# A change to a kernel

A Trainium2 kernel in raw Bass. Each change is traced through the code before it is run; then its result is given, and at the end why.

## The inputs

From the reference program:

~~~python
kernel_name = 'mk_vit_tower_d1_tok_img256_r4_ccaee5'
~~~

The reference program's inputs, by name, type and shape:

~~~text
x: float32 [4, 64, 56, 56]
L0_tok_w1: float32 [192, 64]
L0_tok_b1: float32 [192]
L0_tok_w2: float32 [64, 64]
L0_tok_b2: float32 [64]
L0_tok_pos_emb: float32 [7, 7]
L0_attn_Wq: float32 [64, 64]
L0_attn_Wk: float32 [64, 64]
L0_attn_Wv: float32 [64, 64]
L0_ffn_Wr: float32 [64, 8]
L0_ffn_br: float32 [8]
L0_ffn_W1: float32 [8, 64, 128]
L0_ffn_b1: float32 [8, 128]
L0_ffn_W2: float32 [8, 128, 64]
L0_ffn_b2: float32 [8, 64]
L0_ffn_gamma: float32 [64]
L0_ffn_beta: float32 [64]
~~~

## The kernel

This version passes the check below. Parts that the changes do not touch are left out, as marked.

~~~python
import math
import numpy as np
import concourse.bass as bass
from concourse import mybir
from contextlib import ExitStack
F32 = mybir.dt.float32
F16 = mybir.dt.float16
BF16 = mybir.dt.bfloat16
I32 = mybir.dt.int32
LOW = F16
ALU = mybir.AluOpType
ACT = mybir.ActivationFunctionType
AX = mybir.AxisListType
B, C, HT = 4, 64, 56
WS, NH = 4, 8
WT = WS * WS
NTOK = HT * HT
NW = HT // WS
NPAIR = NW * NW // 2
TILES = -(-NTOK // 128)
UT = 5
UPB = TILES // UT
UNITS = B * UPB
UP = UT * 4
UC = UP * WT
UTOK = UT * 128
HF = UTOK // 2
NE, NF = 8, 128
EPS = 1e-5
RW = HT + 2
RAWW = 6 + HT * RW + 2
KC = 512
NKC = 3
UPRIGHT = 12
REST = NTOK - 128 * UPRIGHT - KC * NKC
CAPACITY = float(math.ceil(B * NTOK * 1.25 / NE))
HEAD_ROWS = 20
C_ID, C_REP, C_HEAD, C_EDGE = 0, 128, 256, 264
C_RANK = C_EDGE + TILES * WT
C_DIAG = C_RANK + NE
C_END = C_DIAG + B
def constants():
    p = np.arange(128)
    c = np.zeros((128, C_END), np.float32)
    c[:, C_ID:C_ID + 128] = np.eye(128)
    m = np.arange(32)
    for j in range(4):
        c[:, C_REP + 32 * j:C_REP + 32 * j + 32] = (p[:, None] // 64 == m[None] // WT) & (p[:, None] % 64 // WT == j) & (p[:, None] % WT == m[None] % WT)
    c[:, C_HEAD:C_HEAD + NH] = p[:, None] % NH == np.arange(NH)[None]
    half = WS // 2
    edge = np.zeros((128, TILES, WT), np.float32)
    for t in range(TILES):
        for q in range(128):
            pair = 4 * t + q // 32
            if pair >= NPAIR:
                continue
            wi, wj = pair // (NW // 2), 2 * (pair % (NW // 2)) + q % 32 // 16
            qi, qj = q % WT // WS, q % WS
            for k in range(WT):
                ki, kj = k // WS, k % WS
                if (wi == NW - 1 and (qi >= half) != (ki >= half)) or (wj == NW - 1 and (qj >= half) != (kj >= half)):
                    edge[q, t, k] = -1e30
    c[:, C_EDGE:C_EDGE + TILES * WT] = edge.reshape(128, -1)
    c[:, C_RANK:C_RANK + NE] = NE - np.arange(NE)[None]
    c[:, C_DIAG:C_DIAG + B] = p[:, None] == np.arange(B)[None]
    return c
W_Q, W_K, W_V, W_O, W_BV, W_B2, W_POS, W_BQ, W_BK = 0, 128, 256, 384, 512, 576, 640, 656, 657
W_END = 658
def vit_tower(nc, x, wts, Wq, Wk, Wv, Wr, br, W1, b1_t, W2, fb2, gamma, beta, cst, out, tok):
    ctx = ExitStack()
    with ctx:
        def sb(name, shape, dt=F32):
            return ctx.enter_context(nc.sbuf_tensor(name, shape, dt))
        def sem(name):
            return ctx.enter_context(nc.semaphore(name))
        two = ctx.enter_context(nc.psum_tensor("banks34", [128, 1024], F32))
        bank = [two[:, 512 * (i - 3):512 * (i - 3) + 512] if i in (3, 4) else ctx.enter_context(nc.psum_tensor(f"bank{i}", [128, 512], F32)) for i in range(8)]
# ... lines 78 to 82 left out
        cs = sb("cs", [128, C_END])
        id16 = sb("id16", [128, 128], F16)
        bias = sb("bias", [128, TILES, WT])
# ... lines 86 to 94 left out
        ident = cs[:, C_ID:C_ID + 128]
        scr = sb("scr", [128, 22300])
        at = [0]
        def cut(n, dt=F32):
            words = n if dt in (F32, I32) else -(-n // 2)
            a = scr[:, at[0]:at[0] + words]
            at[0] += words
            assert at[0] <= 22300, at[0]
            return a if dt == F32 else a.bitcast(dt)
# ... lines 104 to 120 left out
        GROUP = 5
        NP = 2 * GROUP
        GROUPS = TILES // GROUP
        p32 = [cut(UTOK) for _ in range(NP)]
# ... lines 125 to 132 left out
        xt3 = [cut(384) for _ in range(2)]
        hs = [[cut(UTOK) for _ in range(2)] for _ in range(2)]
        y1 = cut(UT * C)
        yo = [cut(UT * C).rearrange("p (t c) -> p t c", c=C) for _ in range(2)]
        y2 = [cut(UT * C) for _ in range(2)]
        w2f = ln_q[:, 0:C]
        wd = cut(NE * (NF + 2 * C)).rearrange("p (e c) -> p e c", e=NE)
        w1d, w2d = wd[:, :, 0:NF], wd[:, :, NF:NF + 2 * C]
        b1d = cut(NE)
        pick = [cut(128) for _ in range(NE)]
        pick1 = [p32[e // 5][:, 128 * (e % 5):128 * (e % 5) + 128] for e in range(NE)]
        gelu1 = cut(1)
        gate = cut(2 * B)
        acc3t = cut(B)
        rt = cut(160)
        cf = cut(2 * B * NE * 2)
        ln_s3 = [ln_s, cut(6 * UT)]
        ln_c3 = [ln_c[:, :], cut(UT * C)]
        w1s = cut(B * 2 * NF).rearrange("p (n f) -> p n f", f=NF)
        w2s = cut(B * 2 * C).rearrange("p (n c) -> p n c", c=C)
        b1s = cut(B * 2)
        b2s = cut(B * C).rearrange("p (b c) -> p b c", c=C)
        wq2, wk2, wv2 = (sb(n, [64, 128]) for n in ("wq2", "wk2", "wv2"))
        an = sb("an", [128, 128])
# ... lines 157 to 162 left out
        ones = sb("ones", [128, 128])
        S = {n: sem(n) for n in (
            "consts_loaded",
            "win_weights_loaded",
            "glob_weights_loaded",
            "expert_weights_loaded",
            "band_ordered",
            "vector_chain",
            "scalar_chain",
# ... lines 172 to 218 left out
            "router_step_tensor",
            "logits_shifted",
            "router_exp_ready",
            "diagonal_ready",
            "diagonal_ready_vector",
            "expert_added",
            "gelu_loaded",
            "first_weights_ready",
            "second_weights_ready",
            "hidden_sums_ready",
            "hidden_ready",
# ... lines 230 to 241 left out
            def __init__(self, eng, name):
                self.eng, self.sem, self.n = eng, S[name], 0
            def __call__(self, ins, lag=0, meanwhile=None):
                self.n += 1
                ins.then_inc(self.sem, 1)
                if meanwhile:
                    meanwhile()
                if self.n > lag:
                    self.eng.wait_ge(self.sem, self.n - lag)
        def halves(ap):
            return ap.rearrange("p (n q) -> p n q", q=WT)
        def bc(ap, shape):
            return ap.to_broadcast(shape)
        def tk(ap, c=C):
            return ap.rearrange("p (t c) -> p t c", c=c)
        def unit_tiles(u):
            return slice(u * UT, u * UT + UT)
        PAIRS = UT * NKC
# ... lines 260 to 293 left out
        WRITES = {"E": 2, "M": 2, "L": 1, "Q": 1, "T": 1, "F": 1, "V": 0}
        WRITE_NS = {"E": 272, "M": 108, "L": 160, "Q": 410, "T": 350, "F": 550}
        READ_NS = {"E": 425, "M": 607, "L": 420, "Q": 900, "T": 450, "F": 1400}
# ... lines 297 to 318 left out
        STAGES = 6
        def unit_of(it, stage):
            u = it - stage
            return u if 0 <= u < UNITS else None
        def bands_needed(u):
            b, s_ = u // UPB, u % UPB
            return NW * b + min(NW, -(-UP * (s_ + 1) // (NW // 2)))
        def band_rows(u):
            s_ = u % UPB
            return list(range(8 * UT * s_ // NW, min(NW, 8 * UT * (s_ + 1) // NW)))
        def band(b, a_):
            return (out[b].rearrange("(a i b j) c -> a b i (j c)", a=NW, i=WS, b=NW)[a_],
                    tok[b].rearrange("(n i j) c -> n i (j c)", i=WS, j=WS)[a_ * NW:(a_ + 1) * NW])
        def out_bank(kind, i, n, part=0):
            return bank[bank_of[kind, i, n, part]]
        SIDES = ((0, 2), (1, 3, 4))
        SIDE_AT = (0, 256)
        def hidden_at(i):
            side = next(z for z in range(2) if i in SIDES[z])
            return SIDE_AT[side] + 128 * SIDES[side].index(i)
        def chosen(n):
            return bank[7 if n == 1 else 1]
        @block.sync
        def _(sp):
            def load_x(b):
                head = HEAD_ROWS if b == 0 else 0
                image = []
                for hf in range(2):
                    off = 4 * (1 - hf)
                    image.append(raw[b % 2][64 * hf:64 * hf + 64, off:off + HT * RW].rearrange("p (r c) -> p r c", c=RW))
                    if head:
                        sp.dma_start(image[hf][:, 0:head, 0:HT], x[b, :, 2:2 + head, :]).then_inc(S["image_head_loaded"], 16)
                for hf, im in enumerate(image):
                    sp.dma_start(im[:, head:HT - 2, 0:HT], x[b, :, 2 + head:HT, :]).then_inc(S[f"image_loaded{b % 2}"], 16)
                    sp.dma_start(im[:, HT - 2:HT, 0:HT], x[b, :, 0:2, :]).then_inc(S[f"image_loaded{b % 2}"], 16)
            sp.dma_start(wt[:, :], wts).then_inc(S["win_weights_loaded"], 16)
            load_x(0)
            load_x(1)
            for d, s in ((wq2, Wq), (wk2, Wk), (wv2, Wv)):
                for hf in range(2):
                    sp.dma_start(d[:, 64 * hf:64 * hf + 64], s).then_inc(S["glob_weights_loaded"], 16)
            sp.dma_start(wr[:, :], Wr).then_inc(S["glob_weights_loaded"], 16)
            sp.dma_start(brr[:, :], br.to_broadcast([B, NE])).then_inc(S["glob_weights_loaded"], 16)
            sp.dma_start(gar[:, :], gamma.to_broadcast([128, C])).then_inc(S["glob_weights_loaded"], 16)
            sp.dma_start(ber[:, :], beta.to_broadcast([128, C])).then_inc(S["glob_weights_loaded"], 16)
            for b in range(2, B):
                sp.wait_ge(S["band_ordered"], NW * (b - 1))
                load_x(b)
            sp.wait_ge(S["window_phase_done"], 1)
            for hf in range(2):
                sp.dma_start(w1d[64 * hf:64 * hf + 64], W1.rearrange("e d f -> d e f")).then_inc(S["expert_weights_loaded"], 16)
            sp.dma_start(w2d[:, :, 0:C], W2.rearrange("e f d -> f e d")).then_inc(S["expert_weights_loaded"], 16)
            sp.dma_start(b1d, b1_t).then_inc(S["expert_weights_loaded"], 16)
            sp.dma_start(w2d[:, :, C:2 * C], fb2.rearrange("(o e) d -> o e d", o=1).to_broadcast([128, NE, C])).then_inc(S["expert_weights_loaded"], 16)
            def bands(u):
                sp.wait_ge(S[f"tokens_out{u % 2}"], 16 * (u // 2 + 1))
                for a_ in band_rows(u)[0::2 if u == UNITS - 1 else 1]:
                    dst, src = band(u // UPB, a_)
                    sp.dma_start(dst, src).then_inc(S["out_stored"], 16)
            for u in range(UNITS):
                sp.wait_ge(S["out_ready"], u + 1)
                dst = tok[u // UPB].rearrange("(t p) c -> p t c", p=128)[:, u % UPB * UT:u % UPB * UT + UT, :]
                sp.dma_start(dst, yo[u % 2]).then_inc(S[f"tokens_out{u % 2}"], 16)
                if u >= 1:
                    bands(u - 1)
            bands(UNITS - 1)
            sp.wait_ge(S["out_stored"], 16 * B * NW)
# ... lines 386 to 388 left out
        def _(g):
# ... lines 390 to 415 left out
            def s_shift(u):
                g.wait_ge(S["scores_max_ready"], 2 * u + 2)
                s = s1.rearrange("p (n k) -> p n k", k=WT)
                g.tensor_tensor(s, s, bc(mx.rearrange("p (n o) -> p n o", o=1), [128, UT * NH, WT]), ALU.subtract).then_inc(S["scores_shifted"], 1)
                g.wait_ge(S["scores_shifted"], u + 1)
            def p_norm(u):
                g.wait_ge(S["win_exp_ready"], 2 * u + 2)
                g.tensor_tensor(pn.rearrange("p (n k) -> p n k", k=WT), pn.rearrange("p (n k) -> p n k", k=WT),
                                bc(rden.rearrange("p (n o) -> p n o", o=1), [128, UT * NH, WT]), ALU.mult).then_inc(S["win_probs_ready"], 1)
                g.wait_ge(S["win_probs_ready"], u + 1)
            def root(n, stats):
                var, y = (stats[:, k * UT:(k + 1) * UT] for k in (3, 4))
                g.wait_ge(S["variance_ready"], n + 1)
                g.tensor_tensor(y, var, nhalf[:, :], ALU.pow).then_inc(S["root_ready"], 1)
# ... lines 430 to 459 left out
            def add_beta(i):
                g.wait_ge(S["expert_input_ready"], i + 1)
                hu = h[:, unit_tiles(i), :]
                ch(g.tensor_tensor(hu, hu, bc(ber[:, :].rearrange("p (o c) -> p o c", o=1), [128, UT, C]), ALU.add))
# ... lines 464 to 471 left out
            def out_rest(u):
# ... lines 473 to 475 left out
                if u >= 2:
                    g.wait_ge(S[f"tokens_out{u % 2}"], 16 * (u // 2))
                g.tensor_tensor(yo[u % 2], y3, h[:, unit_tiles(u), :], ALU.add).then_inc(S["out_ready"], 1)
                g.wait_ge(S["out_ready"], u + 1)
            def add_second_bias(u):
                g.wait_ge(S["expert_input_transposed"], u + 1)
                g.wait_ge(S["second_weights_ready"], 2 * (u // UPB) + 2)
                x3u = x3[:, unit_tiles(u), :]
                g.tensor_tensor(x3u, x3u, bc(b2s[:, u // UPB, :].rearrange("p (o c) -> p o c", o=1), [128, UT, C]), ALU.add).then_inc(S["residual_biased"], 1)
            add_second_bias(0)
            add_second_bias(1)
# ... lines 487 to 494 left out
        def _(a):
# ... lines 496 to 500 left out
            def out_t_copy(u):
                a.wait_ge(S["win_out_transposed"], u + 1)
                if u >= 1:
                    a.wait_ge(S["projection_ready"], u)
                a.activation(ots, bank[7][:, 0:384], ACT.Copy).then_inc(S["win_out_t_copied"], 1)
# ... lines 506 to 513 left out
            def probs_t_copy(u):
                a.wait_ge(S["probs_transposed"], u + 1)
                if u >= 1:
                    a.wait_ge(S["win_out_ready"], u)
                a.activation(pts.rearrange("p n (w k) -> p n w k", k=WT)[:, :, 0::2, :],
                             two[:, 0:UTOK].rearrange("p (n w k) -> p n w k", w=2, k=WT), ACT.Copy).then_inc(S["probs_t_copied"], 1)
            def bias_keys(u):
                a.wait_ge(S["keys_projected"], u + 1)
                if u >= 1:
                    a.wait_ge(S["key_head_masked"], 8 * u)
                a.activation(kk, bank[1][:, 0:UC], ACT.Identity, bias=bkc).then_inc(S["keys_biased"], 1)
            def win_exp(u):
                a.wait_ge(S["scores_shifted"], u + 1)
                if u >= 1:
                    a.wait_ge(S["probs_transposed"], u)
                a.activation(pn, s1, ACT.Exp).then_inc(S["win_exp_ready"], 1)
            def tokens_t_copy(u):
                a.wait_ge(S["tokens_transposed"], u + 1)
                a.activation(xt[:, u * UTOK:(u + 1) * UTOK], bank[2][:, :].bitcast(F16)[:, 0:UTOK], ACT.Copy).then_inc(S["tokens_t_copied"], 1)
            def out_copy(u):
                a.wait_ge(S["win_out_ready"], u + 1)
                if u >= 1:
                    a.wait_ge(S["win_out_transposed"], u)
                a.activation(o[:, 0:UT * C], bank[0][:, 0:UT * C], ACT.Copy).then_inc(S["win_out_picked"], 1)
# ... lines 538 to 554 left out
            def q_high(i, hf):
                if i >= 3 and hf == 0:
                    a.wait_ge(S["energies_ready"], 2 * TILES * (i - 2))
                a.wait_ge(S["job_computed"], job_of["Q", i, hf, 0] + 1)
                a.activation(qh[i % 3][:, HF * hf:HF * hf + HF], out_bank("Q", i, hf)[:, 0:HF], ACT.Copy).then_inc(S["query_high"], 1)
            def unnorm(i):
                a.wait_ge(S["step_added"], (i + 1) * TILES)
                if i >= 1:
                    a.wait_ge(S["job_computed"], job_of["F", i - 1, 0, 0] + 1)
                for hf in range(2):
                    r = slice(64 * hf, 64 * hf + 64)
                    a.activation(un[r, HF * hf:HF * hf + HF], bank[4][r, 0:HF], ACT.Copy).then_inc(S["sums_copied"], 1)
            def exponentials(i, k):
                g = i * TILES + k
                if k == 0 and i >= 1:
                    unnorm(i - 1)
                if g >= NP:
                    a.wait_ge(S["step_added"], g - NP + 1)
                for hf in range(2):
                    a.wait_ge(S["energies_ready"], 2 * g + hf + 1)
                    a.activation(p32[g % NP][:, HF * hf:HF * hf + HF], out_bank("E", i, k, hf)[:, 0:HF], ACT.Exp, scale=sc[:, 1:2]).then_inc(S["exp_ready"], 1)
            for kind, i, n in global_work:
                if kind == "Q":
                    q_high(i, n)
                elif kind == "E":
                    exponentials(i, n)
            unnorm(UNITS - 1)
            def pick_expert(n, e0, e1):
                for e in range(e0, e1):
                    m = n * NE + e
                    if m >= 2 * NE:
                        a.wait_ge(S["expert_added"], m - NE + 1)
                    a.activation(pick[e], ident, ACT.Copy, scale=cf[:, m:m + 1]).then_inc(S["diagonal_ready"], 1)
            for j, (src, dst, n) in enumerate(((3, 4, NE), (3, 4, NE), (17, 18, 2))):
                a.wait_ge(S["logits_shifted"], j + 1)
                a.activation(rt[0:B, 8 * dst:8 * dst + n], rt[0:B, 8 * src:8 * src + n], ACT.Exp).then_inc(S["router_exp_ready"], 1)
            a.activation(gelu1, nhalf[:, 0:1], ACT.Gelu).then_inc(S["gelu_loaded"], 1)
            a.wait_ge(S["router_step_vector"], 4)
            pick_expert(0, 0, NE)
            for u in range(UNITS):
                a.wait_ge(S["expert_input_transposed"], u + 1)
                if u >= 2:
                    a.wait_ge(S["hidden_sums_ready"], 4 * (u - 1))
                a.activation(xt3[u % 2], bank[0][:, 0:384], ACT.Copy).then_inc(S["expert_input_t_copied"], 1)
                if u >= 2:
                    a.wait_ge(S["expert_out_ready"], u - 1)
                if u % UPB == 0:
                    a.wait_ge(S["first_weights_ready"], 2 * (u // UPB) + 2)
                for k in range(2):
                    for side in range(2):
                        n = 2 * k + side
                        a.wait_ge(S["hidden_sums_ready"], 4 * u + n + 1)
                        bk_ = 2 * (u // UPB) + k
                        c0, w = SIDE_AT[side], 128 * len(SIDES[side])
                        a.activation(hs[u % 2][k][:, c0:c0 + w], bank[2 + n][:, 0:w], ACT.Gelu, bias=b1s[:, bk_:bk_ + 1])\
                            .then_inc(S["hidden_ready"], 1)
                r = u % UPB
                if u // UPB + 1 < B and r < 4:
                    pick_expert(2 * (u // UPB) + 2 + r // 2, 4 * (r % 2), 4 * (r % 2) + 4)
            a.wait_ge(S[f"tokens_out{(UNITS - 1) % 2}"], 16 * ((UNITS - 1) // 2 + 1))
            for a_ in band_rows(UNITS - 1)[1::2]:
                dst, src = band(B - 1, a_)
                a.dma_start(dst, src).then_inc(S["out_stored"], 16)
        @block.tensor
        def _(t):
# ... lines 620 to 623 left out
            def keys(u):
                if u >= 1:
                    t.wait_ge(S["keys_biased"], u)
                t.matmul(bank[1][:, 0:UC], wkb, xw[:, u * UC:(u + 1) * UC], start=True, stop=True).then_inc(S["keys_projected"], 1)
            def queries(u):
                if u >= 3:
                    t.wait_ge(S["win_out_picked"], u - 2)
                t.matmul(bank[0][:, 0:UC], wqb, xw[:, u * UC:(u + 1) * UC], start=True, stop=True).then_inc(S["queries_projected"], 1)
# ... lines 632 to 664 left out
            def probs_turn(u):
                t.wait_ge(S["win_probs_ready"], u + 1)
                t.wait_ge(S["values_placed"], 4 * min(u + 2, UNITS))
                for i in range(UT):
                    l = t.transpose(bank[3 + i // 4][:, i % 4 * 128:i % 4 * 128 + 128], pn[:, i * 128:i * 128 + 128], ident)
                l.then_inc(S["probs_transposed"], 1)
# ... lines 671 to 690 left out
            def project(u):
                t.wait_ge(S["win_out_t_copied"], u + 1)
                for j in range(3):
                    l = t.matmul(bank[7][:, 128 * j:128 * j + 128], ots[:, 128 * j:128 * j + 128], w2b, start=True, stop=True)
                l.then_inc(S["projection_ready"], 1)
# ... lines 696 to 730 left out
            def q_proj(i, hf):
                bk_ = freed("Q", i, hf)
                c0 = i * UTOK + hf * HF
                for j in range(3):
                    l = t.matmul(bk_[:, 0:HF], a3[:, j, :], xt[:, c0:c0 + HF], start=j == 0, stop=j == 2)
                l.then_inc(S["job_computed"], 1)
# ... lines 737 to 745 left out
            def q_max_rest(i):
                bk_ = freed("L", i, 0)
                c0 = (i // UPB * TILES + UPRIGHT) * 128 + NKC * KC
                for tt in range(UT):
                    l = t.matmul(bk_[:, REST * tt:REST * tt + REST], qh[i % 3][64:128, tt * 128:tt * 128 + 128], xt[64:128, c0:c0 + REST], start=True, stop=True)
                l.then_inc(S["job_computed"], 1)
# ... lines 752 to 764 left out
            def finish(i):
                t.wait_ge(S["sums_copied"], 2 * i + 2)
                bk_ = freed("F", i, 0)
                for j in range(UT):
                    l = t.matmul(bk_[:, 66 * j:66 * j + 66], un[:, 128 * j:128 * j + 128], wvx[:, :], start=True, stop=True)
                l.then_inc(S["job_computed"], 1)
# ... lines 771 to 803 left out
            def keep_warm(bk_, n):
                for _ in range(n):
                    t.matmul(bk_[:, 0:HF], xt[:, 0:128], xt[:, 0:HF], start=True, stop=True)
# ... lines 807 to 810 left out
            for i in range(TILES):
# ... lines 812 to 814 left out
                l = t.matmul(bank[4][0:64, 383 + B:384 + B], x3[:, (B - 1) * TILES + i, :], ones[:, 0:1], start=i == 0, stop=i == TILES - 1)
            l.then_inc(S["router_step_tensor"], 1)
            t.wait_ge(S["router_step_vector"], 1)
            t.matmul(bank[6][0:B, 16:16 + NE], acc3t[0:64, :], wr[:, :], start=True, stop=True).then_inc(S["router_step_tensor"], 1)
            keep_warm(bank[2], 8)
            t.wait_ge(S["router_step_vector"], 2)
            t.matmul(bank[6][0:B, 32:32 + NE], ones[0:B, 0:B], rt[0:B, 0:NE], start=True, stop=True).then_inc(S["router_step_tensor"], 1)
            keep_warm(bank[2], 36)
            t.wait_ge(S["router_step_vector"], 3)
            t.matmul(bank[6][:, 64:64 + 4 * B * NE], ones[0:B, :], cf[0:B, :], start=True, stop=True).then_inc(S["router_step_tensor"], 1)
            def select(n, e0, e1):
                if n >= 2 and e0 == 0:
                    t.wait_ge(S["second_weights_ready"], n)
                for e in range(e0, e1):
                    if n == 1:
                        t.wait_ge(S["diagonal_ready_vector"], e + 1)
                    else:
                        t.wait_ge(S["diagonal_ready"], (n * NE if n == 0 else (n - 1) * NE) + e + 1)
                    t.matmul(chosen(n)[:, 0:NF + 2 * C], (pick1 if n == 1 else pick)[e], wd[:, e, :], start=e == 0, stop=e == NE - 1)\
                        .then_inc(S["expert_added"], 1)
            def second(u):
                if u >= 2:
                    t.wait_ge(S["expert_out_read"], u - 1)
                if u % UPB == 0:
                    t.wait_ge(S["second_weights_ready"], 2 * (u // UPB) + 2)
                t.wait_ge(S["hidden_ready"], 4 * u + 4)
                for i in range(UT):
                    for k in range(2):
                        l = t.matmul(bank[6 + u % 2][:, C * i:C * i + C], hs[u % 2][k][:, hidden_at(i):hidden_at(i) + 128],
                                     w2s[:, 2 * (u // UPB) + k, :], start=k == 0, stop=k == 1)
                l.then_inc(S["expert_out_ready"], 1)
            def turn(u):
                if u >= 1:
                    t.wait_ge(S["expert_input_t_copied"], u)
                for j, i in enumerate((0, 2, 3)):
                    pair = x3[:, u * UT + i:u * UT + i + 2, :].rearrange("p t c -> p (t c)")
                    l = t.transpose(bank[0][:, 128 * j:128 * j + 128], pair, ident)
                l.then_inc(S["expert_input_transposed"], 1)
            turn(0)
            t.wait_ge(S["expert_weights_loaded"], 16 * 5)
            select(0, 0, NE)
            select(1, 0, NE)
            for u in range(UNITS):
                if u + 1 < UNITS:
                    turn(u + 1)
                t.wait_ge(S["expert_input_t_copied"], u + 1)
                if u % UPB == 0:
                    t.wait_ge(S["first_weights_ready"], 2 * (u // UPB) + 2)
                for k in range(2):
                    for side in range(2):
                        n = 2 * k + side
                        if u >= 1:
                            t.wait_ge(S["hidden_ready"], 4 * (u - 1) + n + 1)
                        r, w = slice(64 * side, 64 * side + 64), 128 * len(SIDES[side])
                        t.matmul(bank[2 + n][:, 0:w], w1s[r, 2 * (u // UPB) + k, :], xt3[u % 2][r, 0:w], start=True, stop=True).then_inc(S["hidden_sums_ready"], 1)
                r = u % UPB
                if u // UPB + 1 < B and r >= 1:
                    select(2 * (u // UPB) + 2 + (r - 1) // 2, 4 * ((r - 1) % 2), 4 * ((r - 1) % 2) + 4)
                if u >= 1:
                    second(u - 1)
                else:
                    keep_warm(bank[6], 10)
            second(UNITS - 1)
        @block.vector
        def _(v_):
            v = v_
            ch = Chain(v, "vector_chain")
            NORM = 6
# ... lines 883 to 906 left out
            def split(src, dst, n):
                ch(v.tensor_copy(dst[:, :, 0:n], src[:, :, 0:n]))
                return v.tensor_tensor(dst[:, :, C:C + n], src[:, :, 0:n], dst[:, :, 0:n], ALU.subtract)
# ... lines 910 to 945 left out
            def score_max(u, part):
                v.wait_ge(S["vector_chain"], part)
                v.wait_ge(S["scores_max_ready"], 2 * u + 1)
                v.tensor_reduce(mx, s1.rearrange("p (n k) -> p n k", k=WT), AX.X, ALU.max).then_inc(S["scores_max_ready"], 1)
            def residual(u):
                v.wait_ge(S["projection_ready"], u + 1)
                hu = h[:, unit_tiles(u), :]
                v.tensor_tensor(hu, bank[7][:, 0:UT * C].rearrange("p (t c) -> p t c", c=C),
                                bc(b2r.rearrange("p (o c) -> p o c", o=1), [128, UT, C]), ALU.add).then_inc(S["residual_ready"], 1)
# ... lines 955 to 964 left out
            def head_key(u, hh):
                v.tensor_scalar(km[:, :, hh, :], halves(kk), cs[:, C_HEAD + hh:C_HEAD + hh + 1], None, ALU.mult).then_inc(S["key_head_masked"], 1)
# ... lines 967 to 1025 left out
            def q_low(i, hf):
                v.wait_ge(S["query_high"], 2 * i + hf + 1)
                c = slice(HF * hf, HF * hf + HF)
                v.tensor_tensor(ql[i % 3][:, c], out_bank("Q", i, hf)[:, 0:HF], qh[i % 3][:, c], ALU.subtract).then_inc(S["job_used"], 1)
            def k_max(i, n, side):
                v.wait_ge(S["job_computed"], job_of["M", i, n, side] + 1)
                if n == 0 and side == 0 and i >= 2:
                    v.wait_ge(S["maxima_ready"], i - 1)
                k = 2 * (n % NKC) + side
                v.tensor_reduce(mxk[i % 2][:, n // NKC, k:k + 1], out_bank("M", i, n, side)[:, 0:KC], AX.X, ALU.max).then_inc(S["job_used"], 1)
            def k_max_rest(i):
                v.wait_ge(S["job_computed"], job_of["L", i, 0, 0] + 1)
                v.tensor_reduce(mxk[i % 2][:, :, 2 * NKC:2 * NKC + 1], out_bank("L", i, 0)[:, 0:UT * REST].rearrange("p (t k) -> p t k", k=REST), AX.X, ALU.max)\
                    .then_inc(S["job_used"], 1)
            def q_shift(i, n):
                v.wait_ge(S["job_computed"], job_of["T", i, n, 0] + 1)
                c = slice(HF * n, HF * n + HF)
                v.tensor_tensor(qh[i % 3][32:64, c], out_bank("T", i, n)[32:64, 0:HF], qh[i % 3][32:64, c], ALU.add).then_inc(S["job_used"], 1)
# ... lines 1044 to 1060 left out
            def close_norm(i, j):
                norm_stage(UNITS + i, j, h[:, unit_tiles(i), :], x3[:, unit_tiles(i), :], i % UPB == UPB - 1, S["expert_input_ready"])
            def image_sums(b):
                v.wait_ge(S["expert_input_ready"], (b + 1) * UPB)
                ch(v.tensor_reduce(acc3[:, b, :], x3[:, b * TILES:(b + 1) * TILES, :].rearrange("p t c -> p c t"), AX.X, ALU.add))
# ... lines 1066 to 1088 left out
            v.wait_ge(S["router_step_tensor"], 1)
            v.tensor_scalar(acc3t[0:64, :], bank[4][0:64, 384:384 + B], 1.0 / NTOK, None, ALU.mult).then_inc(S["router_step_vector"], 1)
            v.wait_ge(S["router_step_tensor"], 2)
            R = lambda j, n=NE: rt[0:B, 8 * j:8 * j + n]
            ch(v.tensor_tensor(R(1), bank[6][0:B, 16:16 + NE], brr[:, :], ALU.add))
            def softmax(src, dst, k):
# ... lines 1095 to 1099 left out
                return v.tensor_scalar(dst, R(4), R(6, 1), None, ALU.mult)
            softmax(R(1), R(0), 1).then_inc(S["router_step_vector"], 1)
            v.wait_ge(S["router_step_tensor"], 3)
            ch(v.reciprocal(R(7), bank[6][0:B, 32:32 + NE]))
            ch(v.tensor_scalar(R(9), R(7), CAPACITY / NTOK, 1.0, ALU.mult, ALU.min))
# ... lines 1105 to 1108 left out
            for k in range(2):
                hot = R(12 + k)
                ch(v.scalar_tensor_tensor(R(14), R(1), R(10)[:, k:k + 1], rank, ALU.is_equal, ALU.mult))
                ch(v.tensor_reduce(R(15, 1), R(14), AX.X, ALU.max))
                ch(v.tensor_scalar(hot, rank, R(15, 1), None, ALU.is_equal))
                if k == 0:
                    ch(v.scalar_tensor_tensor(R(1), hot, -2.0, R(1), ALU.mult, ALU.add))
            v.tensor_scalar(R(17, 2), R(10)[:, 0:2], R(10)[:, 0:1], None, ALU.subtract).then_inc(S["logits_shifted"], 1)
            v.wait_ge(S["router_exp_ready"], 3)
            ch(v.tensor_reduce(R(5, 1), R(18, 2), AX.X, ALU.add))
            ch(v.reciprocal(R(6, 1), R(5, 1)))
            ch(v.tensor_scalar(R(19, 2), R(18, 2), R(6, 1), None, ALU.mult))
            hot2 = rt[0:B, 8 * 12:8 * 14]
            gated = rt[0:B, 8 * 14:8 * 16]
            ch(v.tensor_tensor(gated.rearrange("p (k e) -> p k e", k=2), hot2.rearrange("p (k e) -> p k e", k=2),
                               bc(R(19, 2).rearrange("p (k o) -> p k o", o=1), [B, 2, NE]), ALU.mult))
            cf4 = cf[0:B, :].rearrange("p (z b n) -> p z b n", z=2, b=B)
            diag = bc(cs[0:B, C_DIAG:C_DIAG + B].rearrange("p (b o) -> p b o", o=1), [B, B, 2 * NE])
            for z, part in enumerate((hot2, gated)):
                l = v.tensor_tensor(cf4[:, z], bc(part.rearrange("p (o n) -> p o n", o=1), [B, B, 2 * NE]), diag, ALU.mult)
                if z == 0:
                    ch(l)
                else:
                    l.then_inc(S["router_step_vector"], 1)
            v.wait_ge(S["router_step_tensor"], 4)
            v.tensor_copy(cf[:, :], bank[6][:, 64:64 + 4 * B * NE]).then_inc(S["router_step_vector"], 1)
            v.wait_ge(S["router_step_vector"], 4)
            cz = cf[:, :].rearrange("p (z n e) -> p z n e", z=2, e=NE)
            v.wait_ge(S["step_added"], UNITS * TILES)
            for e in range(NE):
                v.tensor_scalar(pick1[e], ident, cf[:, NE + e:NE + e + 1], None, ALU.mult).then_inc(S["diagonal_ready_vector"], 1)
            v.wait_ge(S["expert_weights_loaded"], 16 * 5)
            ch(v.tensor_reduce(gate, cz[:, 1], AX.X, ALU.add), 1)
            picked = w2f.rearrange("p (n e) -> p n e", e=NE)
            ch(v.tensor_tensor(picked, cz[:, 0], bc(b1d.rearrange("p (o e) -> p o e", o=1), [128, 2 * B, NE]), ALU.mult))
            ch(v.tensor_reduce(b1s, picked, AX.X, ALU.add))
            def choose(n):
                v.wait_ge(S["expert_added"], NE * n + NE)
                b2_ = b2s[:, n // 2, :]
                w1p, w2p, b2p, gt = chosen(n)[:, 0:128], chosen(n)[:, 128:192], chosen(n)[:, 192:256], gate[:, n:n + 1]
                v.tensor_copy(w1s[:, n, :], w1p).then_inc(S["first_weights_ready"], 1)
                if n % 2 == 0:
                    ch(v.tensor_scalar(b2_, b2p, gt, None, ALU.mult))
                else:
                    ch(v.scalar_tensor_tensor(b2_, b2p, gt, b2_, ALU.mult, ALU.add))
                v.wait_ge(S["first_weights_ready"], n + 1)
                v.tensor_scalar(w2s[:, n, :], w2p, gt, None, ALU.mult).then_inc(S["second_weights_ready"], 1)
            choose(0)
            choose(1)
            def norm_tail(u):
                y = ln_s3[u % 2][:, 4 * UT:5 * UT]
                v.wait_ge(S["root_ready"], 2 * UNITS + u + 1)
                if u >= 2:
                    v.wait_ge(S["out_ready"], u - 1)
                v.tensor_tensor(tk(y2[u % 2]), tk(ln_c3[u % 2]), bc(y.rearrange("p (t o) -> p t o", o=1), [128, UT, C]), ALU.mult)\
                    .then_inc(S["out_normed"], 1)
            for u in range(UNITS):
                r = u % UPB
                if u // UPB + 1 < B and r in (1, 3):
                    choose(2 * (u // UPB) + 2 + r // 2)
                v.wait_ge(S["expert_out_ready"], u + 1)
                v.wait_ge(S["residual_biased"], u + 1)
                y3 = tk(y1)
# ... lines 1172 to 1182 left out
                ch(v.tensor_reduce(q, q3, AX.X, ALU.add))
                v.tensor_scalar(var, q, 1.0 / C, EPS, ALU.mult, ALU.add).then_inc(S["variance_ready"], 1)
            norm_tail(UNITS - 1)
_W = ["x", "wts", "Wq", "Wk", "Wv", "Wr", "br", "W1", "b1_t", "W2", "fb2", "gamma", "beta", "cst"]
def kernel(**i):
    import concourse.bacc as bacc
    from concourse.bass_utils import run_bass_kernel_spmd as run
    a = {k: np.asarray(v) for k, v in i.items()}
    w1 = a["L0_tok_w1"].reshape(C, 3, C)
    b1 = a["L0_tok_b1"].reshape(C, 3)
    he = np.arange(C).reshape(C // NH, NH).T.reshape(-1)
    wts = np.zeros((128, W_END), a["x"].dtype)
    for hf in range(2):
        r = slice(64 * hf, 64 * hf + 64)
        for c, m in ((W_Q, w1[:, 0]), (W_K, w1[:, 1]), (W_O, a["L0_tok_w2"])):
            wts[r, c + 64 * hf:c + 64 * hf + 64] = m.T
        wts[r, W_BQ], wts[r, W_BK] = b1[:, 0], b1[:, 1]
        heads = w1[he, 2].T.reshape(C, 4, 2, 8)
        for odd in range(2):
            wts[r, W_V + 64 * odd + 32 * hf:W_V + 64 * odd + 32 * hf + 32] = heads[:, :, odd].reshape(C, 32)
            wts[64 * odd:64 * odd + 64, W_BV + 32 * hf:W_BV + 32 * hf + 32] = b1[he, 2].reshape(4, 2, 8)[:, odd].reshape(32)
    wts[:, W_B2:W_B2 + C] = a["L0_tok_b2"]
    for q in range(WT):
        wts[q::WT, W_POS:W_POS + WT] = a["L0_tok_pos_emb"][3 - q // WS:7 - q // WS, 3 - q % WS:7 - q % WS].reshape(-1)
    given = {
        "x": a["x"], "wts": wts, "Wq": a["L0_attn_Wq"], "Wk": a["L0_attn_Wk"], "Wv": a["L0_attn_Wv"],
        "Wr": a["L0_ffn_Wr"], "br": a["L0_ffn_br"].reshape(1, NE), "W1": a["L0_ffn_W1"], "b1_t": a["L0_ffn_b1"].T, "W2": a["L0_ffn_W2"],
        "fb2": a["L0_ffn_b2"], "gamma": a["L0_ffn_gamma"].reshape(1, C), "beta": a["L0_ffn_beta"].reshape(1, C), "cst": constants(),
    }
    nc = bacc.Bacc("TRN2", target_bir_lowering=False, num_devices=1)
    arrays, args = {}, []
    for name in _W:
        arrays[f"in_{name}"] = np.ascontiguousarray(given[name])
        args.append(nc.dram_tensor(f"in_{name}", arrays[f"in_{name}"].shape, mybir.dt.from_np(arrays[f"in_{name}"].dtype), kind="ExternalInput").ap())
    args.append(nc.dram_tensor("out", (B, NTOK, C), F32, kind="ExternalOutput").ap())
    args.append(nc.dram_tensor("tokens", (B, TILES * 128, C), F32, kind="Internal").ap())
    vit_tower(nc, *args)
    r = run(nc, [arrays], core_ids=[0])
    return r.results[0]["out"]
~~~

## The check

Each version is built for the chip and then run in the instruction-level simulator with its race detector on. The run must end, and the outputs must be finite and agree with the reference within bounds. A version can fail by a data race, a semaphore race, a deadlock, NaN or inf, wrong values, a read of memory that it has not written, or a refusal by the build. The simulator fills memory that was never written with NaN and refuses most reads of bytes that still belong to an earlier tile.

## Change 1, to the kernel above

~~~diff
--- before.py
+++ after.py
@@ -66,7 +66,9 @@
     return c
 W_Q, W_K, W_V, W_O, W_BV, W_B2, W_POS, W_BQ, W_BK = 0, 128, 256, 384, 512, 576, 640, 656, 657
 W_END = 658
-def vit_tower(nc, x, wts, Wq, Wk, Wv, Wr, br, W1, b1_t, W2, fb2, gamma, beta, cst, out, tok):
+X_W1, X_W2, X_B2, X_B1 = 0, NF, NF + C, NF + 2 * C
+X_END = NF + 2 * C + 1
+def vit_tower(nc, x, wts, Wq, Wk, Wv, Wr, br, experts, gamma, beta, cst, out, tok):
     ctx = ExitStack()
     with ctx:
         def sb(name, shape, dt=F32):
@@ -136,21 +138,16 @@
         yo = [cut(UT * C).rearrange("p (t c) -> p t c", c=C) for _ in range(2)]
         y2 = [cut(UT * C) for _ in range(2)]
         w2f = ln_q[:, 0:C]
-        wd = cut(NE * (NF + 2 * C)).rearrange("p (e c) -> p e c", e=NE)
-        w1d, w2d = wd[:, :, 0:NF], wd[:, :, NF:NF + 2 * C]
-        b1d = cut(NE)
-        pick = [cut(128) for _ in range(NE)]
-        pick1 = [p32[e // 5][:, 128 * (e % 5):128 * (e % 5) + 128] for e in range(NE)]
+        chosen = cut(2 * B * X_END).rearrange("p (n c) -> p n c", c=X_END)
+        chosen_at = sb("chosen_at", [B, 2], I32)
         gelu1 = cut(1)
         gate = cut(2 * B)
         acc3t = cut(B)
         rt = cut(160)
-        cf = cut(2 * B * NE * 2)
+        gates = cut(2 * B)
         ln_s3 = [ln_s, cut(6 * UT)]
         ln_c3 = [ln_c[:, :], cut(UT * C)]
-        w1s = cut(B * 2 * NF).rearrange("p (n f) -> p n f", f=NF)
         w2s = cut(B * 2 * C).rearrange("p (n c) -> p n c", c=C)
-        b1s = cut(B * 2)
         b2s = cut(B * C).rearrange("p (b c) -> p b c", c=C)
         wq2, wk2, wv2 = (sb(n, [64, 128]) for n in ("wq2", "wk2", "wv2"))
         an = sb("an", [128, 128])
@@ -165,7 +162,8 @@
             "consts_loaded",
             "win_weights_loaded",
             "glob_weights_loaded",
-            "expert_weights_loaded",
+            "expert_loaded0", "expert_loaded1", "expert_loaded2", "expert_loaded3",
+            "expert_chosen",
             "band_ordered",
             "vector_chain",
             "scalar_chain",
@@ -219,11 +217,7 @@
             "router_step_tensor",
             "logits_shifted",
             "router_exp_ready",
-            "diagonal_ready",
-            "diagonal_ready_vector",
-            "expert_added",
             "gelu_loaded",
-            "first_weights_ready",
             "second_weights_ready",
             "hidden_sums_ready",
             "hidden_ready",
@@ -336,8 +330,6 @@
         def hidden_at(i):
             side = next(z for z in range(2) if i in SIDES[z])
             return SIDE_AT[side] + 128 * SIDES[side].index(i)
-        def chosen(n):
-            return bank[7 if n == 1 else 1]
         @block.sync
         def _(sp):
             def load_x(b):
@@ -365,11 +357,11 @@
                 sp.wait_ge(S["band_ordered"], NW * (b - 1))
                 load_x(b)
             sp.wait_ge(S["window_phase_done"], 1)
-            for hf in range(2):
-                sp.dma_start(w1d[64 * hf:64 * hf + 64], W1.rearrange("e d f -> d e f")).then_inc(S["expert_weights_loaded"], 16)
-            sp.dma_start(w2d[:, :, 0:C], W2.rearrange("e f d -> f e d")).then_inc(S["expert_weights_loaded"], 16)
-            sp.dma_start(b1d, b1_t).then_inc(S["expert_weights_loaded"], 16)
-            sp.dma_start(w2d[:, :, C:2 * C], fb2.rearrange("(o e) d -> o e d", o=1).to_broadcast([128, NE, C])).then_inc(S["expert_weights_loaded"], 16)
+            sp.wait_ge(S["expert_chosen"], 2)
+            for b in range(B):
+                for k in range(2):
+                    e = sp.value_load(chosen_at[b:b + 1, k:k + 1], min_val=0, max_val=NE - 1)
+                    sp.dma_start(chosen[:, 2 * b + k, :], experts[bass.ds(e, 1)].rearrange("e p c -> p (e c)")).then_inc(S[f"expert_loaded{b}"], 16)
             def bands(u):
                 sp.wait_ge(S[f"tokens_out{u % 2}"], 16 * (u // 2 + 1))
                 for a_ in band_rows(u)[0::2 if u == UNITS - 1 else 1]:
@@ -479,7 +471,7 @@
                 g.wait_ge(S["out_ready"], u + 1)
             def add_second_bias(u):
                 g.wait_ge(S["expert_input_transposed"], u + 1)
-                g.wait_ge(S["second_weights_ready"], 2 * (u // UPB) + 2)
+                g.wait_ge(S["second_weights_ready"], 3 * (u // UPB) + 3)
                 x3u = x3[:, unit_tiles(u), :]
                 g.tensor_tensor(x3u, x3u, bc(b2s[:, u // UPB, :].rearrange("p (o c) -> p o c", o=1), [128, UT, C]), ALU.add).then_inc(S["residual_biased"], 1)
             add_second_bias(0)
@@ -579,18 +571,10 @@
                 elif kind == "E":
                     exponentials(i, n)
             unnorm(UNITS - 1)
-            def pick_expert(n, e0, e1):
-                for e in range(e0, e1):
-                    m = n * NE + e
-                    if m >= 2 * NE:
-                        a.wait_ge(S["expert_added"], m - NE + 1)
-                    a.activation(pick[e], ident, ACT.Copy, scale=cf[:, m:m + 1]).then_inc(S["diagonal_ready"], 1)
             for j, (src, dst, n) in enumerate(((3, 4, NE), (3, 4, NE), (17, 18, 2))):
                 a.wait_ge(S["logits_shifted"], j + 1)
                 a.activation(rt[0:B, 8 * dst:8 * dst + n], rt[0:B, 8 * src:8 * src + n], ACT.Exp).then_inc(S["router_exp_ready"], 1)
             a.activation(gelu1, nhalf[:, 0:1], ACT.Gelu).then_inc(S["gelu_loaded"], 1)
-            a.wait_ge(S["router_step_vector"], 4)
-            pick_expert(0, 0, NE)
             for u in range(UNITS):
                 a.wait_ge(S["expert_input_transposed"], u + 1)
                 if u >= 2:
@@ -598,19 +582,14 @@
                 a.activation(xt3[u % 2], bank[0][:, 0:384], ACT.Copy).then_inc(S["expert_input_t_copied"], 1)
                 if u >= 2:
                     a.wait_ge(S["expert_out_ready"], u - 1)
-                if u % UPB == 0:
-                    a.wait_ge(S["first_weights_ready"], 2 * (u // UPB) + 2)
                 for k in range(2):
                     for side in range(2):
                         n = 2 * k + side
                         a.wait_ge(S["hidden_sums_ready"], 4 * u + n + 1)
                         bk_ = 2 * (u // UPB) + k
                         c0, w = SIDE_AT[side], 128 * len(SIDES[side])
-                        a.activation(hs[u % 2][k][:, c0:c0 + w], bank[2 + n][:, 0:w], ACT.Gelu, bias=b1s[:, bk_:bk_ + 1])\
+                        a.activation(hs[u % 2][k][:, c0:c0 + w], bank[2 + n][:, 0:w], ACT.Gelu, bias=chosen[:, bk_, X_B1:X_B1 + 1])\
                             .then_inc(S["hidden_ready"], 1)
-                r = u % UPB
-                if u // UPB + 1 < B and r < 4:
-                    pick_expert(2 * (u // UPB) + 2 + r // 2, 4 * (r % 2), 4 * (r % 2) + 4)
             a.wait_ge(S[f"tokens_out{(UNITS - 1) % 2}"], 16 * ((UNITS - 1) // 2 + 1))
             for a_ in band_rows(UNITS - 1)[1::2]:
                 dst, src = band(B - 1, a_)
@@ -821,22 +800,12 @@
             t.matmul(bank[6][0:B, 32:32 + NE], ones[0:B, 0:B], rt[0:B, 0:NE], start=True, stop=True).then_inc(S["router_step_tensor"], 1)
             keep_warm(bank[2], 36)
             t.wait_ge(S["router_step_vector"], 3)
-            t.matmul(bank[6][:, 64:64 + 4 * B * NE], ones[0:B, :], cf[0:B, :], start=True, stop=True).then_inc(S["router_step_tensor"], 1)
-            def select(n, e0, e1):
-                if n >= 2 and e0 == 0:
-                    t.wait_ge(S["second_weights_ready"], n)
-                for e in range(e0, e1):
-                    if n == 1:
-                        t.wait_ge(S["diagonal_ready_vector"], e + 1)
-                    else:
-                        t.wait_ge(S["diagonal_ready"], (n * NE if n == 0 else (n - 1) * NE) + e + 1)
-                    t.matmul(chosen(n)[:, 0:NF + 2 * C], (pick1 if n == 1 else pick)[e], wd[:, e, :], start=e == 0, stop=e == NE - 1)\
-                        .then_inc(S["expert_added"], 1)
+            t.matmul(bank[6][:, 64:64 + 2 * B], ones[0:B, :], gates[0:B, :], start=True, stop=True).then_inc(S["router_step_tensor"], 1)
             def second(u):
                 if u >= 2:
                     t.wait_ge(S["expert_out_read"], u - 1)
                 if u % UPB == 0:
-                    t.wait_ge(S["second_weights_ready"], 2 * (u // UPB) + 2)
+                    t.wait_ge(S["second_weights_ready"], 3 * (u // UPB) + 3)
                 t.wait_ge(S["hidden_ready"], 4 * u + 4)
                 for i in range(UT):
                     for k in range(2):
@@ -851,25 +820,19 @@
                     l = t.transpose(bank[0][:, 128 * j:128 * j + 128], pair, ident)
                 l.then_inc(S["expert_input_transposed"], 1)
             turn(0)
-            t.wait_ge(S["expert_weights_loaded"], 16 * 5)
-            select(0, 0, NE)
-            select(1, 0, NE)
             for u in range(UNITS):
                 if u + 1 < UNITS:
                     turn(u + 1)
                 t.wait_ge(S["expert_input_t_copied"], u + 1)
                 if u % UPB == 0:
-                    t.wait_ge(S["first_weights_ready"], 2 * (u // UPB) + 2)
+                    t.wait_ge(S[f"expert_loaded{u // UPB}"], 32)
                 for k in range(2):
                     for side in range(2):
                         n = 2 * k + side
                         if u >= 1:
                             t.wait_ge(S["hidden_ready"], 4 * (u - 1) + n + 1)
                         r, w = slice(64 * side, 64 * side + 64), 128 * len(SIDES[side])
-                        t.matmul(bank[2 + n][:, 0:w], w1s[r, 2 * (u // UPB) + k, :], xt3[u % 2][r, 0:w], start=True, stop=True).then_inc(S["hidden_sums_ready"], 1)
-                r = u % UPB
-                if u // UPB + 1 < B and r >= 1:
-                    select(2 * (u // UPB) + 2 + (r - 1) // 2, 4 * ((r - 1) % 2), 4 * ((r - 1) % 2) + 4)
+                        t.matmul(bank[2 + n][:, 0:w], chosen[r, 2 * (u // UPB) + k, X_W1:X_W1 + NF], xt3[u % 2][r, 0:w], start=True, stop=True).then_inc(S["hidden_sums_ready"], 1)
                 if u >= 1:
                     second(u - 1)
                 else:
@@ -1110,6 +1073,7 @@
                 hot = R(12 + k)
                 ch(v.scalar_tensor_tensor(R(14), R(1), R(10)[:, k:k + 1], rank, ALU.is_equal, ALU.mult))
                 ch(v.tensor_reduce(R(15, 1), R(14), AX.X, ALU.max))
+                v.tensor_scalar(chosen_at[:, k:k + 1], R(15, 1), -1.0, float(NE), ALU.mult, ALU.add).then_inc(S["expert_chosen"], 1)
                 ch(v.tensor_scalar(hot, rank, R(15, 1), None, ALU.is_equal))
                 if k == 0:
                     ch(v.scalar_tensor_tensor(R(1), hot, -2.0, R(1), ALU.mult, ALU.add))
@@ -1118,43 +1082,24 @@
             ch(v.tensor_reduce(R(5, 1), R(18, 2), AX.X, ALU.add))
             ch(v.reciprocal(R(6, 1), R(5, 1)))
             ch(v.tensor_scalar(R(19, 2), R(18, 2), R(6, 1), None, ALU.mult))
-            hot2 = rt[0:B, 8 * 12:8 * 14]
-            gated = rt[0:B, 8 * 14:8 * 16]
-            ch(v.tensor_tensor(gated.rearrange("p (k e) -> p k e", k=2), hot2.rearrange("p (k e) -> p k e", k=2),
-                               bc(R(19, 2).rearrange("p (k o) -> p k o", o=1), [B, 2, NE]), ALU.mult))
-            cf4 = cf[0:B, :].rearrange("p (z b n) -> p z b n", z=2, b=B)
-            diag = bc(cs[0:B, C_DIAG:C_DIAG + B].rearrange("p (b o) -> p b o", o=1), [B, B, 2 * NE])
-            for z, part in enumerate((hot2, gated)):
-                l = v.tensor_tensor(cf4[:, z], bc(part.rearrange("p (o n) -> p o n", o=1), [B, B, 2 * NE]), diag, ALU.mult)
-                if z == 0:
-                    ch(l)
-                else:
-                    l.then_inc(S["router_step_vector"], 1)
+            diag = bc(cs[0:B, C_DIAG:C_DIAG + B].rearrange("p (b o) -> p b o", o=1), [B, B, 2])
+            v.tensor_tensor(gates[0:B, :].rearrange("p (b k) -> p b k", k=2), bc(R(19, 2).rearrange("p (o k) -> p o k", o=1), [B, B, 2]), diag, ALU.mult)\
+                .then_inc(S["router_step_vector"], 1)
             v.wait_ge(S["router_step_tensor"], 4)
-            v.tensor_copy(cf[:, :], bank[6][:, 64:64 + 4 * B * NE]).then_inc(S["router_step_vector"], 1)
-            v.wait_ge(S["router_step_vector"], 4)
-            cz = cf[:, :].rearrange("p (z n e) -> p z n e", z=2, e=NE)
-            v.wait_ge(S["step_added"], UNITS * TILES)
-            for e in range(NE):
-                v.tensor_scalar(pick1[e], ident, cf[:, NE + e:NE + e + 1], None, ALU.mult).then_inc(S["diagonal_ready_vector"], 1)
-            v.wait_ge(S["expert_weights_loaded"], 16 * 5)
-            ch(v.tensor_reduce(gate, cz[:, 1], AX.X, ALU.add), 1)
-            picked = w2f.rearrange("p (n e) -> p n e", e=NE)
-            ch(v.tensor_tensor(picked, cz[:, 0], bc(b1d.rearrange("p (o e) -> p o e", o=1), [128, 2 * B, NE]), ALU.mult))
-            ch(v.tensor_reduce(b1s, picked, AX.X, ALU.add))
-            def choose(n):
-                v.wait_ge(S["expert_added"], NE * n + NE)
-                b2_ = b2s[:, n // 2, :]
-                w1p, w2p, b2p, gt = chosen(n)[:, 0:128], chosen(n)[:, 128:192], chosen(n)[:, 192:256], gate[:, n:n + 1]
-                v.tensor_copy(w1s[:, n, :], w1p).then_inc(S["first_weights_ready"], 1)
-                if n % 2 == 0:
-                    ch(v.tensor_scalar(b2_, b2p, gt, None, ALU.mult))
-                else:
-                    ch(v.scalar_tensor_tensor(b2_, b2p, gt, b2_, ALU.mult, ALU.add))
-                v.wait_ge(S["first_weights_ready"], n + 1)
-                v.tensor_scalar(w2s[:, n, :], w2p, gt, None, ALU.mult).then_inc(S["second_weights_ready"], 1)
-            choose(0)
-            choose(1)
+            ch(v.tensor_copy(gate, bank[6][:, 64:64 + 2 * B]))
+            def weigh(b):
+                v.wait_ge(S[f"expert_loaded{b}"], 32)
+                b2_ = b2s[:, b, :]
+                for k in range(2):
+                    n = 2 * b + k
+                    gt = gate[:, n:n + 1]
+                    b2p = chosen[:, n, X_B2:X_B2 + C]
+                    if k == 0:
+                        ch(v.tensor_scalar(b2_, b2p, gt, None, ALU.mult))
+                    else:
+                        v.scalar_tensor_tensor(b2_, b2p, gt, b2_, ALU.mult, ALU.add).then_inc(S["second_weights_ready"], 1)
+                    v.tensor_scalar(w2s[:, n, :], chosen[:, n, X_W2:X_W2 + C], gt, None, ALU.mult).then_inc(S["second_weights_ready"], 1)
+            weigh(0)
             def norm_tail(u):
                 y = ln_s3[u % 2][:, 4 * UT:5 * UT]
                 v.wait_ge(S["root_ready"], 2 * UNITS + u + 1)
@@ -1163,9 +1108,8 @@
                 v.tensor_tensor(tk(y2[u % 2]), tk(ln_c3[u % 2]), bc(y.rearrange("p (t o) -> p t o", o=1), [128, UT, C]), ALU.mult)\
                     .then_inc(S["out_normed"], 1)
             for u in range(UNITS):
-                r = u % UPB
-                if u // UPB + 1 < B and r in (1, 3):
-                    choose(2 * (u // UPB) + 2 + r // 2)
+                if u // UPB + 1 < B and u % UPB == 2:
+                    weigh(u // UPB + 1)
                 v.wait_ge(S["expert_out_ready"], u + 1)
                 v.wait_ge(S["residual_biased"], u + 1)
                 y3 = tk(y1)
@@ -1183,7 +1127,7 @@
                 ch(v.tensor_reduce(q, q3, AX.X, ALU.add))
                 v.tensor_scalar(var, q, 1.0 / C, EPS, ALU.mult, ALU.add).then_inc(S["variance_ready"], 1)
             norm_tail(UNITS - 1)
-_W = ["x", "wts", "Wq", "Wk", "Wv", "Wr", "br", "W1", "b1_t", "W2", "fb2", "gamma", "beta", "cst"]
+_W = ["x", "wts", "Wq", "Wk", "Wv", "Wr", "br", "experts", "gamma", "beta", "cst"]
 def kernel(**i):
     import concourse.bacc as bacc
     from concourse.bass_utils import run_bass_kernel_spmd as run
@@ -1204,10 +1148,15 @@
     wts[:, W_B2:W_B2 + C] = a["L0_tok_b2"]
     for q in range(WT):
         wts[q::WT, W_POS:W_POS + WT] = a["L0_tok_pos_emb"][3 - q // WS:7 - q // WS, 3 - q % WS:7 - q % WS].reshape(-1)
+    experts = np.zeros((NE, 128, X_END), a["x"].dtype)
+    for hf in range(2):
+        experts[:, 64 * hf:64 * hf + 64, X_W1:X_W1 + NF] = a["L0_ffn_W1"]
+    experts[:, :, X_W2:X_W2 + C] = a["L0_ffn_W2"]
+    experts[:, :, X_B2:X_B2 + C] = a["L0_ffn_b2"][:, None, :]
+    experts[:, :, X_B1] = a["L0_ffn_b1"]
     given = {
         "x": a["x"], "wts": wts, "Wq": a["L0_attn_Wq"], "Wk": a["L0_attn_Wk"], "Wv": a["L0_attn_Wv"],
-        "Wr": a["L0_ffn_Wr"], "br": a["L0_ffn_br"].reshape(1, NE), "W1": a["L0_ffn_W1"], "b1_t": a["L0_ffn_b1"].T, "W2": a["L0_ffn_W2"],
-        "fb2": a["L0_ffn_b2"], "gamma": a["L0_ffn_gamma"].reshape(1, C), "beta": a["L0_ffn_beta"].reshape(1, C), "cst": constants(),
+        "Wr": a["L0_ffn_Wr"], "br": a["L0_ffn_br"].reshape(1, NE), "experts": experts, "gamma": a["L0_ffn_gamma"].reshape(1, C), "beta": a["L0_ffn_beta"].reshape(1, C), "cst": constants(),
     }
     nc = bacc.Bacc("TRN2", target_bir_lowering=False, num_devices=1)
     arrays, args = {}, []
~~~

### Trace

1. The hunks in order.
- Signature and `X_*`: `W1, b1_t, W2, fb2` become one DRAM tensor `experts`, 257 columns per row.
- Buffers: `wd`, `b1d`, `pick`, `pick1`, `cf`, `w1s`, `b1s` go; `chosen` [128, 8, 257], `chosen_at` [4, 2] I32 and `gates` [128, 8] come.
- Semaphores: `expert_loaded0..3` and `expert_chosen` come; `expert_weights_loaded`, `diagonal_ready`, `diagonal_ready_vector`, `expert_added` and `first_weights_ready` go.
- The function `chosen(n)` (banks 7 and 1) goes.
- Sync queue: five loads become eight indexed loads behind `expert_chosen`.
- GpSimd: `add_second_bias` waits for 3 per image.
- ScalarE: `pick_expert` and two waits go; the Gelu bias comes from `chosen`.
- TensorE: `select` goes, the last router matmul writes 8 columns of bank 6, and the hidden matmuls read `chosen` after `expert_loaded`.
- VectorE: index write, `gates`, `gate` from bank 6, `weigh` in place of `choose`, and the `step_added` wait goes.
- Host: `experts` is packed.

2. Space in `scr`. Removed words: 2048 + 8 + 1024 + 128 + 1024 + 8 = 4240. Added: 2056 + 8 = 2064. The scratch shrinks, and `chosen_at` adds 8 bytes per partition outside it.

3. Is the index right? `rank` is defined in left-out lines; constants hold `NE - np.arange(NE)`. With expert 3 chosen, `R(15, 1)` is 5, and `-1.0 * 5 + 8` gives 3. The reduction that makes `R(15, 1)` is inside `ch`, whose lag of 0 waits for it. Each trip increments `expert_chosen` once, so sync's wait for 2 covers both columns. On trip 1 the reduction overwrites `R(15, 1)` after several chained VectorE instructions that follow the index write; the Trainium skill's PSUM page gives VectorE a strict FIFO queue, so the earlier reader is behind it. Indices lie in 0..7, as the `min_val` and `max_val` bounds say.

4. Do the loads fit their readers? `experts[bass.ds(e, 1)].rearrange("e p c -> p (e c)")` is [128, 257], as is `chosen[:, 2 * b + k, :]`. Two loads per image at 16 each make 32, and every wait on these semaphores is for 32, the full total, so no partial count passes. Host packing puts W1 at 0..127 on both halves, W2 at 128..191, the second bias at 192..255 and b1 at column 256, matching `X_W1`, `X_W2`, `X_B2`, `X_B1`. The old window scratch under these bytes is covered by `window_phase_done`, still waited for.

5. Does ScalarE read the bias column before it lands? It lost `first_weights_ready`, but each Gelu waits for `hidden_sums_ready` of `4 * u + n + 1`. That increment comes from a matmul issued after TensorE waited for `expert_loaded{u // UPB}`. For u = 0, 5, 10 and 15 the wait is met on images 0, 1, 2 and 3; other units follow in the same queue. The order is transitive and sufficient.

6. Gate values. `R(19, 2)` is chained before `gates` is formed. On partition p, `gates[p, 2b + k]` is the gate times `diag[p, b]`, so the ones matmul over four partitions yields gate n = 2b + k on all partitions. The third `router_step_vector` increment is this write, and TensorE waits for 3. No printed wait for 4 remains on that semaphore.

7. Counts in `weigh`. Per image: one increment at k = 0 (`w2s`), two at k = 1 (`b2_`, `w2s`), total 3. Waits of 3, 6, 9 and 12 match images 0..3. The k = 0 bias is chained before k = 1 reads it. `weigh(1)` runs at u = 2, before unit 5, and its loads were issued without needing any output, so no cycle appears in the printed lines.

8. Which waits went with the removed blocks? VectorE's `step_added` wait protected `pick1`, which lay in `p32`; that write is gone. TensorE's waits on `diagonal_ready` and `diagonal_ready_vector` in `select`, and on `first_weights_ready` at u = 0, also went. Those were increments made after VectorE had copied bank 6 into `cf`, so they told TensorE that bank 6 had been read. Does anything replace them?

9. The reader now is `ch(v.tensor_copy(gate, bank[6][:, 64:64 + 2 * B]))`, after `v.wait_ge(S["router_step_tensor"], 4)`. TensorE's next write of bank 6 is at u = 0: `keep_warm(bank[6], 10)`, ten matmuls into `bk_[:, 0:HF]` with HF = 320. Columns 64..71 lie within 0..319, on the same 128 partitions.

10. TensorE's waits between the gates matmul and that call, at u = 0: `turn(0)` has none; `turn(1)` waits for `expert_input_t_copied` 1; then the same semaphore at 1; then `expert_loaded0` at 32; no `hidden_ready` wait since u is 0.
- `expert_input_t_copied` comes from ScalarE, whose last dependence on VectorE is `logits_shifted` 3, raised before `gates` is computed.
- `expert_loaded0` comes from sync, which waits for `expert_chosen` 2, raised earlier still on VectorE.
Neither implies that the gate copy has run. The first wait that does, `second_weights_ready` in `second(0)`, is reached at u = 1, after `keep_warm`.

11. Could timing hide it? The expert loads take longer than the short VectorE tail, so values would probably survive, but that is no ordering. The Trainium skill's PSUM page says a TensorE write and a VectorE read of one bank and quadrant must be guarded by a semaphore, and that overlap raises a collision. The detector works on exactly such unordered pairs.

12. Other banks. Hidden matmuls into banks 2 to 5 follow ScalarE's `unnorm` through `expert_input_t_copied`, and VectorE's read of bank 4 through `router_step_vector` 1. Banks 1 and 7 lose only traffic.

13. Weighing: indices, packing, counts and gates hold. The one open place is bank 6, where VectorE's gate copy and the `keep_warm` matmuls have lost the wait between them. The forecast is a data race there.

Verdict before the run: it fails with a data race (chance of passing: 8 in 100).

### Result

The version failed with a data race.

~~~text
PsumBankConflict: PSUM bank conflict (core 0): PE WRITE(bank6) and the earlier DVE READ(bank6) both use PSUM bank 6, partitions 0-31, and nothing orders them: the earlier instruction is DVE instruction #1537 and engine PE is only synchronized with DVE instructions through #1536.
Prior Instruction I-17081 : DVE TensorCopy wait:S[router_step_tensor]>=4 out=[dt.float32@scr_set+16505:[[22300, 128], [1, 8]]] in=[dt.float32@bank6_set+64:[[512, 128], [1, 8]]]  update:S[vector_chain]++1
Current Instruction I-13513 :  PE Matmult out=[dt.float32@bank6_set:[[512, 128], [1, 320]]] in=[dt.float16@xt_set:[[12800, 128], [1, 320]], dt.float16@xt_set:[[12800, 128], [1, 128]]] start_tensor_calc=True stop_tensor_calc=True tile_size=(128, 128) tile_position=(0, 0) 
~~~

## Trying a fix

Steps 9 and 10 found this fault: DVE #1537, the TensorCopy of bank 6 columns 64 to 71, signals only `vector_chain`, while the PE matmul writing 320 columns is known ordered through #1536. The repair tried here signals TensorE from that copy and waits before `keep_warm(bank[6], 10)`.

~~~diff
--- before.py
+++ after.py
@@ -837,4 +837,5 @@
                     second(u - 1)
                 else:
+                    t.wait_ge(S["router_step_vector"], 4)
                     keep_warm(bank[6], 10)
             second(UNITS - 1)
@@ -1087,5 +1088,6 @@
                 .then_inc(S["router_step_vector"], 1)
             v.wait_ge(S["router_step_tensor"], 4)
-            ch(v.tensor_copy(gate, bank[6][:, 64:64 + 2 * B]))
+            v.tensor_copy(gate, bank[6][:, 64:64 + 2 * B]).then_inc(S["router_step_vector"], 1)
+            v.wait_ge(S["router_step_vector"], 4)
             def weigh(b):
                 v.wait_ge(S[f"expert_loaded{b}"], 32)
~~~

The copy becomes the fourth `router_step_vector` increment, as in the passing kernel, and TensorE waits for it before writing bank 6. VectorE still waits for its own copy before `weigh(0)`. The copy needs only `router_step_tensor` 4, issued earlier on TensorE, so no cycle arises. One chain increment fewer is absorbed by `ch` counting its own calls. The remaining risk is a later race, or a slot moved in `scr`, that the first error hid. Chance of passing: 85 in 100.

The patched version passed the check.

The run confirms that the copy's increment and TensorE's wait for it close the race, and that no other fault stood behind it in the simulator; the patched version was not run on a chip. The patch cures the fault and keeps the indexed loads. It gives up the freedom of the ten warm-up matmuls to start before the gate copy has finished. Moving the warm-up matmuls to bank 1, which lost its `select` traffic, might serve too, through the call's bank argument; the earlier use of bank 1 rests on lines left out.

## Why change 1 failed

The rule is in the Trainium skill's PSUM page: a TensorE write and a VectorE read of one bank and quadrant at once raise `PSUM_COLLISION`, and the read can be wrong. Before the change, TensorE's waits in `select` and on `first_weights_ready` followed VectorE's copy of bank 6 into `cf`. A chip would be harmed if the two overlapped. The expert loads may make that unlikely in time, but they do not order the gate copy.

The trace in hindsight. Steps 8 to 10 decided it: they listed the waits that left with `select`, asked what they had guarded, and traced TensorE's remaining waits to VectorE work before the gate copy.

Step 10 is inexact where it calls `logits_shifted` 3 ScalarE's last dependence on VectorE: through `expert_input_transposed` 1, ScalarE also follows TensorE's wait for `router_step_vector` 3, the write of `gates`. That write still comes before the gate copy, so the conclusion stands.

Steps 3, 4 and 7 leaned on left-out lines, step 3 for `rank` and step 4 for the earlier use of the bytes under `chosen`; the patched version keeps the index write, the loads and `weigh` unchanged and passes.

To carry over. When a change deletes work between a PSUM read and a later matmul into the same bank and quadrant, list the waits deleted with it and check that some wait still orders the matmul after the read, for dummy warm-up matmuls too.
